# A change to a kernel

A Trainium2 kernel in raw Bass. Each change is traced through the code before it is run; then its result is given, and at the end why.

## The inputs

From the reference program:

~~~python
kernel_name = 'mk_conv_attn_hybrid_d2_conv_nchw384_r2_b8c695'
~~~

The reference program's inputs, by name, type and shape:

~~~text
x: float32 [8, 192, 32, 32]
L0_conv_q_w: float32 [192, 192]
L0_conv_q_gamma: float32 [192]
L0_conv_q_beta: float32 [192]
L0_conv_q_mean: float32 [192]
L0_conv_q_var: float32 [192]
L0_conv_k_w: float32 [192, 192]
L0_conv_k_gamma: float32 [192]
L0_conv_k_beta: float32 [192]
L0_conv_k_mean: float32 [192]
L0_conv_k_var: float32 [192]
L0_conv_v_w: float32 [192, 192]
L0_conv_v_gamma: float32 [192]
L0_conv_v_beta: float32 [192]
L0_conv_v_mean: float32 [192]
L0_conv_v_var: float32 [192]
L0_conv_p_w: float32 [192, 192]
L0_conv_p_gamma: float32 [192]
L0_conv_p_beta: float32 [192]
L0_conv_p_mean: float32 [192]
L0_conv_p_var: float32 [192]
L1_attn_Wq: float32 [192, 192]
L1_attn_Wk: float32 [192, 192]
L1_attn_Wv: float32 [192, 192]
L1_attn_Wo: float32 [192, 192]
L1_attn_bo: float32 [192]
L1_ffn_gate_w: float32 [192, 4]
L1_ffn_gate_b: float32 [4]
L1_ffn_w1: float32 [4, 192, 768]
L1_ffn_b1: float32 [4, 768]
L1_ffn_w2: float32 [4, 768, 192]
L1_ffn_b2: float32 [4, 192]
~~~

## The kernel

This version passes the check below. Parts that the changes do not touch are left out, as marked.

~~~python
# ... lines 1 to 4 stand in the diff
F32 = mybir.dt.float32
F16 = mybir.dt.float16
BF16 = mybir.dt.bfloat16
ALU = mybir.AluOpType
ACT = mybir.ActivationFunctionType
AX = mybir.AxisListType
B, C, N = 8, 192, 1024
P = 128
CC = C // 2
NT = N // P
QB = 512
NB = N // QB
TB = QB // P
TAIL = C - P
GROUPS = 32
SPIKE_HEADS = 8
HEADS, D = 6, C // 6
PAIRS = HEADS // 2
EXPERTS, HID = 4, 4 * C
HC = HID // P
CHUNKS = EXPERTS * HC
QK_PARTS = 3
# ... lines 27 to 37 left out
MAGIC = 1.5 * 2.0 ** 23
# ... lines 39 to 41 left out
K_ID, K_MKQ, K_MQK, K_GRP, K_BLK = 0, P, 2 * P, 3 * P, 3 * P + CC
K_ROW, K_TIE = 3 * P + 2 * CC, 3 * P + 2 * CC + 1
K_COLS = K_TIE + EXPERTS * EXPERTS
FRONT_STEPS, TAIL_STEPS = 53, 33
M_ITEMS = [(b, t, half, pair) for b in range(NB) for t in range(b * TB, (b + 1) * TB)
           for half in range(b + 1) for pair in range(PAIRS)]
E_ITEMS = [(b, pair, kc) for b in range(NB) for pair in range(PAIRS) for kc in range((b + 1) * TB)]
NM, NE = len(M_ITEMS), len(E_ITEMS)
# ... lines 50 to 54 left out
TAIL_AT = ({"wo": 18.5, "residual": 18.5, "norm": 22.5, "turn": 25.5, "high": 26.5, "low": 26.5, "scores": 29.5,
# ... lines 56 to 74 stand in the diff
        self.due = next(part, None)
    def until(self, step):
        while self.due is not None and self.due <= step:
            self.due = next(self.part, None)
    def finish(self):
        while self.due is not None:
            self.due = next(self.part, None)
class Count:
    def __init__(self):
        self.n = 0
    def more(self, n):
        self.n += n
        return self.n
def run_ends():
    return [j for j, (b, pair, kc) in enumerate(E_ITEMS) if kc == (b + 1) * TB - 1]
def build(nc, x_ch, x_tok, consts, w_conv, bn, w_in, w_out, b1, b2, gate_b, out):
    with ExitStack() as ctx:
# ... lines 92 to 98 left out
        def at(s, img, n):
            return img * per_image[s.name] + n
# ... lines 101 to 108 left out
        group = kst[0:CC, K_GRP:K_GRP + CC]
# ... lines 110 to 125 left out
        tmp = sb("tmp", [P, NT * 2 * C], F32)
        xs = sb("xs", [CC + 1, 2, N], F16)
        ai = xs
        kv32 = sb("kv32", [CC, 2, CC], F32)
# ... lines 130 to 139 left out
        qk = qk_all[:, :].rearrange("p (half j n) -> p half j n", half=2, j=QK_PARTS)
# ... lines 141 to 147 left out
        kvi = as16[:, 0:NT * 2 * C].rearrange("p (t c) -> p t c", t=NT)
        qi = as16[0:CC, 2 * NT * C:2 * NT * C + 2 * N].rearrange("p (c n) -> p c n", c=2)
# ... lines 150 to 163 left out
        gn_s = sb("gn_s", [CC, 2], F32)
        gn_d = sb("gn_d", [CC, 2, 4], F32)
        gn_v = sb("gn_v", [CC, 2], F32)
        gn_m = sb("gn_m", [CC, 2], F32)
        gn_b = sb("gn_b", [CC, 2], F32)
        g_st = [sb("g_var", [CC, 2], F32), sb("g_pow", [CC, 2], F32), sb("g_tmp", [CC, 2], F32)]
# ... lines 170 to 201 left out
        ps = ctx.enter_context(nc.psum_tensor("ps", [P, 8, QB], F32))
# ... lines 203 to 212 left out
        bn_ps = sem("bn_ps")
# ... lines 214 to 217 left out
        front_step = sem("front_step", FRONT_STEPS)
        gn_rhs = sem("gn_rhs", 2)
        gn_ps = sem("gn_ps", 2)
        var_ready = sem("var_ready", 2)
# ... lines 222 to 224 left out
        xs_ready = sem("xs_ready", 2)
        q_ps = sem("q_ps", 2 * NB)
        q_relu = sem("q_relu", 2 * NB)
        kv_ps = sem("kv_ps", NT)
        kv_relu = sem("kv_relu", NT)
        q_int = sem("q_int", NB)
        kv_int = sem("kv_int", NT // 2)
# ... lines 232 to 234 left out
        a_int = sem("a_int", NB)
# ... lines 236 to 243 left out
        qk_lo = sem("qk_lo", QK_PARTS * NB)
# ... lines 245 to 255 left out
        e_done = sem("e_done", NE)
        pv_done = sem("pv_done", NE)
        rden_ready = sem("rden_ready", NORM_STEPS * NB * PAIRS)
        o_done = sem("o_done", NB * PAIRS)
# ... lines 260 to 268 left out
        gate_used = sem("gate_used", NB)
# ... lines 270 to 276 left out
        y_used = sem("y_used", NB * EXPERTS)
# ... lines 278 to 288 left out
# ... lines 289 to 297 stand in the diff
                for b in range(NB):
                    tok = slice(b * QB, (b + 1) * QB)
                    sp.wait_ge(qk_hi, at(qk_hi, img, QK_PARTS * (b + 1)))
                    sp.wait_ge(qk_lo, at(qk_lo, img, QK_PARTS * (b + 1)))
# ... lines 302 to 323 left out
            def load_later(i):
                sp.wait_ge(stage_lo, 4 if i == 0 else len(pieces) + i)
# ... lines 326 to 336 stand in the diff
            def project(dst, high, low, cols, tok, tokens_stationary):
                for n, (w, a, c) in enumerate(((win_h, high, 0), (win_l, high, 0), (win_h, low, 0),
# ... lines 339 to 357 left out
            def scores(img, j):
# ... lines 359 to 366 left out
                for a in range(2):
# ... lines 368 to 373 left out
                    if diagonal:
                        for keys in HALVES:
# ... lines 376 to 427 stand in the diff
                                           qi[:, m, b * QB:(b + 1) * QB], start=(n == 0), stop=(n == 1))
# ... lines 429 to 435 stand in the diff
                        mm = pe.matmul(ps[:, 4 + t // 2, (t % 2) * C:(t % 2 + 1) * C],
                                       ai[0:rows, c, t * P:(t + 1) * P], w[0:rows, c, 3 * C:4 * C],
                                       start=(n == 0), stop=(n == 3))
# ... lines 439 to 450 stand in the diff
                    project(ps[:, 4 + i % 4, :], ah, al, slice(COL_QK + j * P, COL_QK + (j + 1) * P),
# ... lines 452 to 458 stand in the diff
                                 slice(COL_V, COL_V + C), slice(t * P, (t + 1) * P), True)
# ... lines 460 to 466 stand in the diff
                    if i == NM // 3:
# ... lines 468 to 493 left out
            def tail(img, b, later):
                when, bank = TAIL_AT[b], 2 + 2 * b
# ... lines 496 to 501 stand in the diff
                    tok = slice(t * P, (t + 1) * P)
                    pe.matmul(dst, o32[:, 0, tok], wo32[:, 0, :], start=True, stop=False)
# ... lines 504 to 516 left out
            def attend(img, later):
                def weigh(j):
                    b, pair, kc = E_ITEMS[j]
                    run = b * PAIRS + pair
                    bank = PV_BANK[run]
                    q0 = max(0, kc - b * TB) * P
                    last = kc == (b + 1) * TB - 1
                    if kc == 0:
                        if run >= 2:
                            pe.wait_ge(o_done, at(o_done, img, run - 1))
                        elif later:
                            pe.wait_ge(h_act, at(h_act, img, 0))
                    pe.wait_ge(e_done, at(e_done, img, j + 1))
                    for a in range(2):
                        mm = pe.matmul(ps[a * 2 * D:(a + 1) * 2 * D, bank, q0:QB],
                                       v32[:, kc * PAIRS + pair, a * D:(a + 2) * D],
# ... lines 533 to 538 stand in the diff
                    if j == 3:
                        if later:
                            pe.wait_ge(y_used, at(y_used, img, 0))
# ... lines 542 to 547 stand in the diff
                def hidden(i):
                    b, n = divmod(i, CHUNKS)
                    if i == 0:
                        pe.wait_ge(o_done, at(o_done, img, NB * PAIRS - 1))
# ... lines 552 to 584 left out
                for i in range(NB * CHUNKS + F_LAG):
# ... lines 586 to 593 left out
# ... lines 594 to 602 stand in the diff
                    for c in range(2):
                        mm = pe.transpose(ps[0:CC + 1, p, n * C + c * CC:n * C + (c + 1) * CC],
# ... lines 605 to 613 stand in the diff
            attend(0, False)
            pe.wait_ge(stage_lo, n_pieces)
            for img in range(B - 1):
                experts(img, Aside(front(img + 1, True)))
                attend(img + 1, True)
# ... lines 619 to 667 stand in the diff
                    act.wait_ge(v_ps, at(v_ps, img, t // 2 + 1))
                    act.activation(v32_heads[:, t * PAIRS:(t + 2) * PAIRS, 0:3:2, :],
# ... lines 670 to 676 stand in the diff
# ... lines 677 to 688 left out
            def high_of_piece(i):
                kind, c0, w = later_pieces[i]
                act.wait_ge(stage_in[1], 16 * (len(pieces) // 2 + i + 1))
                act.activation(wout_h_flat[:, c0:c0 + w], stage[:, 1, 0:w], ACT.Copy, scale=W_SCALE)\
# ... lines 693 to 698 stand in the diff
                    bank = 4 + 2 * (j % 2)
                    scale = float(1 / (A_SCALE * A_SCALE * np.sqrt(D)))
                    if j == 3 and previous is not None:
                        act.wait_ge(h_lo, at(h_lo, img, 0))
                    if j >= N_P32:
                        act.wait_ge(pv_done, at(pv_done, img, j - N_P32 + 1))
                    act.activation(p32[j % N_P32][:, :, q0:QB], ps[:, bank:bank + 2, q0:QB],
                                   ACT.Exp, scale=scale).then_inc(e_done, 1)
                    if j == 4 and previous is not None:
                        store(previous, 1)
                    if previous is None and j in LATER_AT:
# ... lines 710 to 715 stand in the diff
                aside = Aside(tail(img, 1))
                for i in range(NB * CHUNKS):
                    n = i % CHUNKS
                    act.wait_ge(h_ps, at(h_ps, img, i + 1))
                    if i == 0:
                        act.wait_ge(pv_done, at(pv_done, img, NE))
                    if i >= N_H:
                        act.wait_ge(h_lo, at(h_lo, img, i - N_H + 1))
                    act.activation(h32[:, i % N_H, :], ps[:, H_BANK[i], :], ACT.Gelu,
                                   scale=1 / (U_SCALE * W_SCALE), bias=b1_sb[:, n:n + 1])\
                       .then_inc(h_act, 1)
                    if i >= N_H:
                        act.wait_ge(f2_done, at(f2_done, img, i - N_H + 1))
                    elif i == 0 and img == 0:
                        act.wait_ge(stage_lo, n_pieces)
                    act.wait_ge(h_act, at(h_act, img, i + 1))
                    act.activation(h_h[:, i % N_H, :], h32[:, i % N_H, :], ACT.Copy, scale=A_SCALE)\
                       .then_inc(h_hi, 1)
                    aside.until(i)
                    following.until(i)
                    if i == CHUNKS + 4:
                        store(img, 0)
                following.finish()
# ... lines 739 to 741 left out
            for dst, src in ((b1_sb[:, :], b1), (b2_st[:, :], b2), (gb_sb[:, :, :], gate_b),
                             (wo32[:, :, :], w_out[:, CHUNKS * C:].rearrange("p (k c) -> p k c", k=2))):
# ... lines 744 to 750 stand in the diff
                dst = {"head": win_h, "tail": win_t, "out": wout_h_flat}[kind][:, c0:c0 + w]
                act.activation(dst, src, ACT.Copy, scale=W_SCALE).then_inc(stage_hi, 1)
# ... lines 753 to 764 left out
        def _(pool):
# ... lines 766 to 774 left out
            def group_power(img):
                pool.wait_ge(var_ready, at(var_ready, img, 1))
                nc.gpsimd.tensor_tensor(g_st[1][:, :], g_st[0][:, :], minus_half[0:CC, 0:2], ALU.pow)\
                  .then_inc(pow_done, 1)
# ... lines 779 to 792 left out
            def attend(img):
                pool.wait_ge(var_ready, at(var_ready, img, 2))
                nc.gpsimd.tensor_tensor(norm1.pow[:, :], norm1.var[:, :], minus_half[:, 0:NT], ALU.pow)\
                  .then_inc(pow_done, 1)
                spread_keys(img)
                def power_of_tail(b):
# ... lines 799 to 804 stand in the diff
# ... lines 805 to 808 left out
# ... lines 809 to 815 stand in the diff
        @block.vector
        def _(dve):
# ... lines 818 to 842 left out
            def normalized_block(norm, img, src, b, tiles, step, steps, signal):
                for n, t in zip(tiles, range(b * TB, (b + 1) * TB)):
                    V.tensor_scalar(u[:, t, 0:C], src[:, t, :], norm.mean[:, n:n + 1],
                                    norm.rstd[:, n:n + 1], ALU.subtract, ALU.mult).then_inc(step, 1)
# ... lines 847 to 855 stand in the diff
                        V.bn_stats(gn_st[:, c, s, :], xc[:, c, s * 512:(s + 1) * 512]).then_inc(front_step, 1)
# ... lines 857 to 865 stand in the diff
                dve.wait_ge(front_step, at(front_step, img, steps.more(1)))
                V.tensor_tensor(gn_d[:, :, :], gn_d[:, :, :], gn_d[:, :, :], ALU.mult).then_inc(front_step, 1)
                dve.wait_ge(front_step, at(front_step, img, steps.more(1)))
                V.scalar_tensor_tensor(out=gn_d[:, :, :], in0=part[:, :, :, 2], scalar=4 / N,
# ... lines 870 to 908 stand in the diff
                dve.wait_ge(front_step, at(front_step, img, steps.more(1)))
# ... lines 910 to 916 stand in the diff
                    dve.wait_ge(front_step, at(front_step, img, steps.more(1)))
                    V.tensor_scalar(ai[0:CC, :, b * QB:(b + 1) * QB], tx[:, :, b * QB:(b + 1) * QB],
# ... lines 919 to 925 stand in the diff
                    ins = V.scalar_tensor_tensor(
                        out=t1[:, 2 * i:2 * i + 2, :],
                        in0=ps[:, 4 + i, 0:2 * C].rearrange("p (t c) -> p t c", t=2), scalar=1 / SPIKE_SCALE,
# ... lines 929 to 947 stand in the diff
                                           in1=ah[:, :, b * QB:(b + 1) * QB], op0=ALU.mult,
# ... lines 949 to 962 stand in the diff
# ... lines 963 to 980 left out
            def tail(img, b, later):
# ... lines 982 to 1055 left out
                V.scalar_tensor_tensor(out=gate[:, tiles, :], in0=gpr[:, :, :],
                                       scalar=1 / (A_SCALE * W_SCALE),
                                       in1=gt2[:, :, None].broadcast_to(each),
# ... lines 1059 to 1065 stand in the diff
                    bank = PV_BANK[run]
# ... lines 1067 to 1078 left out
                    else:
# ... lines 1080 to 1082 left out
                        for a in range(2):
                            row, h = 3 * a * D, (2 * pair + a) % 4
                            ins = V.tensor_tensor(o32[h * D:(h + 1) * D, pair // 2, :],
# ... lines 1086 to 1091 stand in the diff
                    if run < len(ends) and j >= ends[run] + 3:
# ... lines 1093 to 1095 left out
                    if not later and j - 2 in LATER_AT:
                        i = LATER_AT.index(j - 2)
                        kind, c0, w = later_pieces[i]
                        dve.wait_ge(stage_hi, len(pieces) + i + 1)
# ... lines 1100 to 1105 stand in the diff
                    for part in range(NORM_PARTS):
                        normalize(run, part)
            def experts(img, following):
                def add_expert(y):
                    b, e = divmod(y, EXPERTS)
                    dve.wait_ge(f2_done, at(f2_done, img, (y + 1) * HC))
                    for t in range(TB):
                        n = b * TB + t
                        if y and t == 0:
                            dve.wait_ge(y_used, at(y_used, img, y))
                        ins = V.scalar_tensor_tensor(
                            out=acc[:, n, :], in0=ps[:, 2 + t // 2, (t % 2) * C:(t % 2 + 1) * C],
                            scalar=gate[:, n, e:e + 1], in1=acc[:, n, :], op0=ALU.mult, op1=ALU.add)
                    ins.then_inc(y_used, 1)
                aside = Aside(tail(img, 1, True))
                for i in range(NB * CHUNKS + F_LAG):
                    following.until(i - 0.5)
                    if i >= F_LAG and (i - F_LAG) % HC == HC - 1:
                        add_expert((i - F_LAG) // HC)
                    if i < NB * CHUNKS:
                        if i >= N_H:
                            dve.wait_ge(f2_done, at(f2_done, img, i - N_H + 1))
                        s = i % N_H
                        dve.wait_ge(h_hi, at(h_hi, img, i + 1))
                        V.scalar_tensor_tensor(out=h_l[:, s, :], in0=h32[:, s, :], scalar=A_SCALE,
                                               in1=h_h[:, s, :], op0=ALU.mult, op1=ALU.subtract)\
                         .then_inc(h_lo, 1)
                    aside.until(i)
                    following.until(i)
                following.finish()
            setup = Count()
            def step(ins):
                ins.then_inc(setup_dve, 1)
                dve.wait_ge(setup_dve, setup.more(1))
            def newton(y, v, a, into):
# ... lines 1141 to 1150 stand in the diff
            step(V.tensor_tensor(bn_t[:, 2, :], bn_t[:, 1, :], bn_st[:, :, 0], ALU.mult))
            step(V.tensor_tensor(bn_t[:, 0, :], bn_t[:, 2, :], bn_st[:, :, 2], ALU.mult))
            V.tensor_tensor(bn_t[:, 3, :], bn_st[:, :, 1], bn_t[:, 0, :], ALU.subtract).then_inc(bn_ready, 1)
# ... lines 1154 to 1164 stand in the diff
                step(V.scalar_tensor_tensor(out=three, in0=three, scalar=W_SCALE, in1=ps[0:CC, 0:3, 0:C],
# ... lines 1166 to 1168 left out
                                 ps[CC:CC + 1, 0:3, C:2 * C], SPIKE_SCALE, None, ALU.mult))
# ... lines 1170 to 1176 stand in the diff
            step(V.tensor_scalar(mask_qk[:, :], kst[:, K_MQK:K_MQK + P], MASKED, None, ALU.mult))
            for n, (kind, c0, w) in enumerate(pieces):
                dve.wait_ge(stage_hi, n + 1)
                rows = slice(TAIL, P) if kind == "tail" else slice(0, P)
                hi = {"head": win_h, "tail": win_t, "out": wout_h_flat}[kind][rows, c0:c0 + w]
                lo = {"head": win_l, "tail": win_t, "out": wout_l_flat}[kind][rows, c0:c0 + w]
# ... lines 1183 to 1199 stand in the diff
# ... lines 1200 to 1253 left out
~~~

## The check

Each version is built for the chip and then run in the instruction-level simulator with its race detector on. The run must end, and the outputs must be finite and agree with the reference within bounds. A version can fail by a data race, a semaphore race, a deadlock, NaN or inf, wrong values, a read of memory that it has not written, or a refusal by the build. The simulator fills memory that was never written with NaN and refuses most reads of bytes that still belong to an earlier tile.

## Change 1, to the kernel above

~~~diff
--- before.py
+++ after.py
@@ -1,4 +1,5 @@
 from contextlib import ExitStack
+from itertools import chain
 import numpy as np
 import concourse.bass as bass
 from concourse import mybir
@@ -56,19 +57,28 @@
             "gate": 29.5, "best": 31.5},
            {"wo": 4, "residual": 4, "norm": 6, "turn": 9, "high": 9, "low": 9, "scores": 10,
             "gate": 10, "best": 13})
-FRONT_AT = {"stats": 3, "sums": 4.5, "sums2": 5.5, "variance": 5.5, "clip": 6, "xs": 8.5,
-            "q": 10.5, "q_int": 11.5, "kv": 12.5, "kv_int": 13, "kvm": 16.5, "kvm_split": 17.5,
+FIRST_AT = {"stats": 3, "sums": 4.5, "sums2": 5.5, "variance": 5.5, "clip": 6, "relu": 7.5, "xs": 8.5,
+            "q": 10.5, "q1": 12.5, "q_int": 11.5, "kv": 12.5, "kv_int": 13, "kvm": 16.5, "kvm_split": 17.5,
             "attn": 18.5, "attn_int": 18.5, "p": 19.5, "residual": 19.5, "norm": 22, "turn": 24,
             "high": 25, "low": 25, "qk": 26, "qk_lo": 26, "v": 30, "maxima": 34.5}
+EARLY_AT = {"stats": 0, "sums": 3, "sums2": 4.5, "variance": 4.5, "clip": 7, "relu": 8, "xs": 9.5}
+FRONT_AT = {"q": 4, "q1": 6, "q_int": 5, "kv": 7, "kv_int": 7.5, "kvm": 11, "kvm_split": 12,
+            "attn": 13, "attn_int": 13, "p": 14, "residual": 14, "norm": 16.5, "turn": 18.5,
+            "high": 19.5, "low": 19.5, "qk": 20.5, "qk_lo": 20.5, "v": 24.5, "maxima": 28.5}
 PIECE_AT = (10, 12, 14, 16, 18)
 LATER_AT = (6, 18)
-PER_CHUNK = 2.75
+PER_CHUNK = 2
 NORM_PARTS = 3
 NORM_STEPS = 4
+GROUP_BANK, KVM_BANK = 2, 6
 PV_BANK = (0, 1, 0, 1, 0, 1)
 H_BANK = (0, 6) + tuple(i % 2 for i in range(2, NB * CHUNKS))
-def maximum_step(i):
-    return FRONT_AT["maxima"] + int(2 * i / PER_CHUNK) / 2
+def maximum_step(when, i):
+    return when["maxima"] + int(2 * i / PER_CHUNK) / 2
+def query_bank(later, b, m):
+    return 6 + m if later else 6 - 2 * b + m
+def key_value_bank(later, t):
+    return 6 + t % 2 if later else 4 + (t + 2) % 4
 class Aside:
     def __init__(self, part):
         self.part = part
@@ -289,9 +299,10 @@
         block = ctx.enter_context(nc.Block())
         @block.sync
         def _(sp):
-            def load(img):
+            def load_channels(img):
                 sp.wait_ge(xs_ready, at(xs_ready, img, 0))
                 sp.dma_start(xc[:, :, :], x_ch[img]).then_inc(x_ch_in, 16)
+            def load_tokens(img):
                 sp.wait_ge(t1_ready, at(t1_ready, img, 0))
                 sp.dma_start(xt[:, :, :], x_tok[img]).then_inc(x_tok_in, 16)
             def spread(img):
@@ -326,11 +337,14 @@
                 kind, c0, w = later_pieces[i]
                 sp.dma_start(stage[:, 1, 0:w], w_out[:, c0:c0 + w]).then_inc(stage_in[1], 16)
             load_later(0)
+            load_channels(1)
             for img in range(B - 1):
                 spread(img)
                 if img == 0:
                     load_later(1)
-                load(img + 1)
+                load_tokens(img + 1)
+                if img + 2 < B:
+                    load_channels(img + 2)
             spread(B - 1)
         @block.tensor
         def _(pe):
@@ -376,52 +390,61 @@
                             mm = pe.matmul(ps[keys, bank, q0:q0 + P], identb[:, keys],
                                            mask_kq[:, :], start=False, stop=True)
                 mm.then_inc(e_ps, 1)
+            def early(img, when):
+                yield when["sums"]
+                pe.wait_ge(gn_rhs, at(gn_rhs, img, 1))
+                if img > 1:
+                    pe.wait_ge(y_used, at(y_used, img - 1, 0))
+                pe.matmul(ps[0:CC, GROUP_BANK, 0:2], group, gn_s[:, :], start=True, stop=True)\
+                  .then_inc(gn_ps, 1)
+                yield when["sums2"]
+                pe.wait_ge(gn_rhs, at(gn_rhs, img, 2))
+                pe.matmul(ps[0:CC, GROUP_BANK, 2:4], group, gn_v[:, :], start=True, stop=True)\
+                  .then_inc(gn_ps, 1)
             def front(img, later):
-                yield FRONT_AT["sums"]
-                pe.wait_ge(gn_rhs, at(gn_rhs, img, 1))
-                if later:
-                    pe.wait_ge(e_done, at(e_done, img, 0))
-                pe.matmul(ps[0:CC, 7, 0:2], group, gn_s[:, :], start=True, stop=True)\
-                  .then_inc(gn_ps, 1)
-                yield FRONT_AT["sums2"]
-                pe.wait_ge(gn_rhs, at(gn_rhs, img, 2))
-                pe.matmul(ps[0:CC, 7, 2:4], group, gn_v[:, :], start=True, stop=True)\
-                  .then_inc(gn_ps, 1)
+                when = FRONT_AT if later else FIRST_AT
                 for b in range(NB):
-                    yield FRONT_AT["q"] + 2 * b
+                    yield when["q1" if b else "q"]
                     if b == 0:
                         pe.wait_ge(xs_ready, at(xs_ready, img, 2))
+                        if later:
+                            pe.wait_ge(e_done, at(e_done, img, 0))
                     elif later:
-                        pe.wait_ge(gate_used, at(gate_used, img, 0))
+                        pe.wait_ge(q_relu, at(q_relu, img, 2))
                     for m in range(2):
                         for n, (w, c) in enumerate(((wc_h, 0), (wc_l, 0), (wc_h, 1), (wc_l, 1))):
-                            mm = pe.matmul(ps[0:CC, 6 - 2 * b + m, :], w[0:CC, c, m * CC:(m + 1) * CC],
+                            mm = pe.matmul(ps[0:CC, query_bank(later, b, m), :], w[0:CC, c, m * CC:(m + 1) * CC],
                                            xs[0:CC, c, b * QB:(b + 1) * QB], start=(n == 0), stop=(n == 3))
                         mm.then_inc(q_ps, 1)
                 for t in range(NT):
                     if t % 2 == 0:
-                        yield FRONT_AT["kv"] + t // 2
-                    if t < 4:
+                        yield when["kv"] + t // 2
+                    if later:
+                        pe.wait_ge(*((q_relu, at(q_relu, img, t + 3)) if t < 2 else
+                                     (kv_relu, at(kv_relu, img, t - 1))))
+                    elif t < 4:
                         pe.wait_ge(q_relu, at(q_relu, img, t + 1))
                     else:
                         pe.wait_ge(kv_relu, at(kv_relu, img, t - 3))
                     for n, (w, c) in enumerate(((wc_h, 0), (wc_l, 0), (wc_h, 1), (wc_l, 1))):
                         rows = CC + 1 if c == 0 else CC
-                        mm = pe.matmul(ps[:, 4 + (t + 2) % 4, 0:2 * C], xs[0:rows, c, t * P:(t + 1) * P],
+                        mm = pe.matmul(ps[:, key_value_bank(later, t), 0:2 * C], xs[0:rows, c, t * P:(t + 1) * P],
                                        w[0:rows, c, C:3 * C], start=(n == 0), stop=(n == 3))
                     mm.then_inc(kv_ps, 1)
-                yield FRONT_AT["kvm"] + 0.5
+                yield when["kvm"] + 0.5
                 pe.wait_ge(kv_int, at(kv_int, img, NT // 2))
                 for m in range(2):
                     for t in range(NT):
-                        mm = pe.matmul(ps[0:CC, 4, m * CC:(m + 1) * CC], kvi[:, t, m * CC:(m + 1) * CC],
+                        mm = pe.matmul(ps[0:CC, KVM_BANK, m * CC:(m + 1) * CC], kvi[:, t, m * CC:(m + 1) * CC],
                                        kvi[:, t, C + m * CC:C + (m + 1) * CC],
                                        start=(t == 0), stop=(t == NT - 1))
                 mm.then_inc(kvm_ps, 1)
                 for b in range(NB):
-                    yield FRONT_AT["attn"] + b
+                    yield when["attn"] + b
                     pe.wait_ge(kv_split, at(kv_split, img, 1))
                     pe.wait_ge(q_int, at(q_int, img, b + 1))
+                    if b == 0 and later:
+                        pe.wait_ge(gate_used, at(gate_used, img, 0))
                     for m in range(2):
                         for n, w in enumerate((kv_h, kv_l)):
                             mm = pe.matmul(ps[0:CC, 4 + 2 * b + m, :], w[:, m, :],
@@ -429,7 +452,7 @@
                     mm.then_inc(at_ps, 1)
                 for t in range(NT):
                     if t % TB == 0:
-                        yield FRONT_AT["p"] + t // TB
+                        yield when["p"] + t // TB
                         pe.wait_ge(a_int, at(a_int, img, t // TB + 1))
                     for n, (w, c) in enumerate(((wc_h, 0), (wc_l, 0), (wc_h, 1), (wc_l, 1))):
                         rows = CC + 1 if c == 0 else CC
@@ -439,12 +462,12 @@
                     if t % 2:
                         mm.then_inc(p_ps, 1)
                 for b in range(NB):
-                    yield FRONT_AT["turn"] + b + 0.5
+                    yield when["turn"] + b + 0.5
                     pe.wait_ge(a_ready, at(a_ready, img, b + 1))
                     transpose_block(b, 4 + 2 * b).then_inc(a_tr, 1)
                 for i in range(QK_PARTS * NB):
                     b, j = divmod(i, QK_PARTS)
-                    yield FRONT_AT["qk"] + i // 2 + (0.5 if i % 2 else 0)
+                    yield when["qk"] + i // 2 + (0.5 if i % 2 else 0)
                     pe.wait_ge(al_done, at(al_done, img, 1 if i < 2 else 2))
                     if i >= 4:
                         pe.wait_ge(qk_lo, at(qk_lo, img, i - 3))
@@ -452,7 +475,7 @@
                             slice(b * QB, (b + 1) * QB), False).then_inc(qk_ps, 1)
                 for t in range(NT):
                     if t % 4 == 0:
-                        yield FRONT_AT["v"] + t // 4
+                        yield when["v"] + t // 4
                     if t % 2 == 0:
                         pe.wait_ge(qk_lo, at(qk_lo, img, min(5 + t // 2, QK_PARTS * NB)))
                     mm = project(ps[:, 4 + t // 2, (t % 2) * C:(t % 2 + 1) * C], ah, al,
@@ -460,7 +483,7 @@
                     if t % 2:
                         mm.then_inc(v_ps, 1)
                 for i, (b, t, half, pair) in enumerate(M_ITEMS):
-                    yield maximum_step(i)
+                    yield maximum_step(when, i)
                     if i == 0:
                         pe.wait_ge(heads_in[0], at(heads_in[0], img, whole(heads_in[0])))
                         pe.wait_ge(keys_in[0], at(keys_in[0], img, whole(keys_in[0])))
@@ -496,6 +519,8 @@
                 yield when["wo"]
                 if b:
                     pe.wait_ge(e_done, at(e_done, img, NE))
+                elif img + 1 < B:
+                    pe.wait_ge(var_ready, at(var_ready, img + 1, 1))
                 pe.wait_ge(o_done, at(o_done, img, (b + 1) * PAIRS))
                 for t in range(TB):
                     dst = ps[:, bank + t // 2, (t % 2) * C:(t % 2 + 1) * C]
@@ -533,6 +558,7 @@
                                        p32[j % N_P32][:, a, q0:QB], start=(kc == 0), stop=last)
                     mm.then_inc(pv_done, 1)
                 aside = Aside(tail(img, 0, later))
+                following = Aside(early(img + 1, EARLY_AT) if img + 1 < B else iter(()))
                 for j in range(NE + PV_LAG):
                     if 2 <= j < NE:
                         scores(img, j)
@@ -542,6 +568,7 @@
                         maximum_rows(img, 1, 3)
                     if j >= PV_LAG:
                         weigh(j - PV_LAG)
+                    following.until(j)
                     aside.until(j)
                 aside.finish()
             def experts(img, following):
@@ -594,9 +621,9 @@
                     aside.until(i)
                     following.until(i)
                 following.finish()
-            first = Aside(front(0, False))
+            first = Aside(chain(early(0, FIRST_AT), front(0, False)))
             pe.wait_ge(small_in, 16 * n_small)
-            first.until(FRONT_AT["sums"])
+            first.until(FIRST_AT["sums"])
             pe.wait_ge(bn_ready, 2)
             for what, n in ((bn_t[:, 2, :], 0), (bn_t[:, 3, :], 1)):
                 for p in range(3):
@@ -605,9 +632,9 @@
                                           what[:, 4 * c + 1 + p:4 * c + 2 + p].broadcast_to([CC, CC + 1]),
                                           ident[0:CC, 0:CC])
             mm.then_inc(bn_ps, 1)
-            first.until(FRONT_AT["sums2"])
+            first.until(FIRST_AT["sums2"])
             pe.wait_ge(consts_ready, 1)
-            first.until(FRONT_AT["turn"])
+            first.until(FIRST_AT["turn"])
             pe.wait_ge(stage_lo, len(pieces))
             first.finish()
             pe.wait_ge(b2_ready, 1)
@@ -619,49 +646,53 @@
             experts(B - 1, Aside(iter(())))
         @block.scalar
         def _(act):
+            tx = tmp[0:CC, 0:2 * N].rearrange("p (c n) -> p c n", c=2)
             def rows_of_maxima(img, b, bank):
                 act.wait_ge(mrow_ps, at(mrow_ps, img, b + 1))
                 act.activation(mrow[:, b * QB:(b + 1) * QB], ps[0:2 * HEADS, bank, :], ACT.Copy)\
                    .then_inc(mrow_done, 1)
-            def front(img, later):
-                yield FRONT_AT["xs"] - 1
+            def early(img, when):
+                yield when["relu"]
                 act.wait_ge(gn_ready, at(gn_ready, img, 1))
-                if later:
-                    act.wait_ge(o_done, at(o_done, img, 0))
-                tx = tmp[0:CC, 0:2 * N].rearrange("p (c n) -> p c n", c=2)
+                if img:
+                    act.wait_ge(a_int, at(a_int, img, 0))
                 for c in range(2):
-                    yield FRONT_AT["xs"] - 1 + c
+                    yield when["relu"] + c
                     act.activation(tx[:, c, :], xc[:, c, :], ACT.Relu, scale=g_rstd[:, c:c + 1],
                                    bias=gn_b[:, c:c + 1]).then_inc(x_relu, 1)
+            def front(img, later):
+                when = FRONT_AT if later else FIRST_AT
                 for i in range(2 * NB):
                     b, m = divmod(i, 2)
                     if m == 0:
-                        yield FRONT_AT["q"] + 2 * b
+                        yield when["q1" if b else "q"]
                     act.wait_ge(q_ps, at(q_ps, img, i + 1))
-                    act.activation(tx[:, m, b * QB:(b + 1) * QB], ps[0:CC, 6 - 2 * b + m, :], ACT.Relu,
+                    act.activation(tx[:, m, b * QB:(b + 1) * QB], ps[0:CC, query_bank(later, b, m), :], ACT.Relu,
                                    scale=q_sb[:, m, 0:1], bias=q_sb[:, m, 1:2]).then_inc(q_relu, 1)
                 for t in range(NT):
                     if t % 2 == 0:
-                        yield FRONT_AT["kv"] + t // 2
+                        yield when["kv"] + t // 2
                     if t == 0:
                         act.wait_ge(q_int, at(q_int, img, NB))
+                        if later:
+                            act.wait_ge(o_done, at(o_done, img, 0))
                     act.wait_ge(kv_ps, at(kv_ps, img, t + 1))
-                    act.activation(tmp[:, t * 2 * C:(t + 1) * 2 * C], ps[:, 4 + (t + 2) % 4, 0:2 * C],
+                    act.activation(tmp[:, t * 2 * C:(t + 1) * 2 * C], ps[:, key_value_bank(later, t), 0:2 * C],
                                    ACT.Relu, scale=1 / SPIKE_SCALE).then_inc(kv_relu, 1)
                 for b in range(NB):
-                    yield FRONT_AT["high"] + b
+                    yield when["high"] + b
                     act.wait_ge(a_tr, at(a_tr, img, b + 1))
                     act.activation(ah[:, :, b * QB:(b + 1) * QB], ps[:, 4 + 2 * b:6 + 2 * b, :],
                                    ACT.Copy, scale=U_SCALE).then_inc(ah_done, 1)
                 for i in range(QK_PARTS * NB):
                     b, j = divmod(i, QK_PARTS)
-                    yield FRONT_AT["qk"] + (i + 1) // 2
+                    yield when["qk"] + (i + 1) // 2
                     act.wait_ge(qk_ps, at(qk_ps, img, i + 1))
                     act.activation(qk[:, 0, j, b * QB:(b + 1) * QB], ps[:, 4 + i % 4, :], ACT.Copy,
                                    scale=A_SCALE / (U_SCALE * W_SCALE)).then_inc(qk_hi, 1)
                 for t in range(0, NT, 2):
                     if t % 4 == 0:
-                        yield FRONT_AT["v"] + t // 4
+                        yield when["v"] + t // 4
                     if t == 0:
                         if later:
                             act.wait_ge(pv_done, at(pv_done, img, 0))
@@ -670,7 +701,7 @@
                                    ps[:, 4 + t // 2, 0:2 * C].rearrange("p (g a d) -> p g a d", a=2, d=D),
                                    ACT.Copy,
                                    scale=A_SCALE / (U_SCALE * W_SCALE)).then_inc(v_hi, 1)
-                yield maximum_step(NM // 2 - 1)
+                yield maximum_step(when, NM // 2 - 1)
                 rows_of_maxima(img, 0, 4)
             def store(img, b):
                 act.wait_ge(y_used, at(y_used, img, (b + 1) * EXPERTS))
@@ -693,6 +724,7 @@
                    .then_inc(stage_hi, 1)
             def attend(img, previous=None):
                 aside = Aside(tail(img, 0))
+                following = Aside(early(img + 1, EARLY_AT) if img + 1 < B else iter(()))
                 for j, (b, pair, kc) in enumerate(E_ITEMS):
                     act.wait_ge(e_ps, at(e_ps, img, j + 1))
                     q0 = max(0, kc - b * TB) * P
@@ -710,6 +742,7 @@
                         high_of_piece(LATER_AT.index(j))
                     if j == 3:
                         rows_of_maxima(img, 1, 3)
+                    following.until(j)
                     aside.until(j)
                 aside.finish()
             def experts(img, following):
@@ -744,7 +777,7 @@
                 act.dma_start(dst, src).then_inc(late_in, 16)
             act.wait_ge(setup_dve, 1)
             act.activation(bn_t[:, 1, :], bn_t[:, 0, :], ACT.Sqrt).then_inc(setup_act, 1)
-            first = Aside(front(0, False))
+            first = Aside(chain(early(0, FIRST_AT), front(0, False)))
             for n, (kind, c0, w) in enumerate(pieces):
                 act.wait_ge(stage_in[n % 2], 16 * (n // 2 + 1))
                 src = stage[:, n % 2, 0:w]
@@ -799,6 +832,8 @@
                     pool.wait_ge(var2_ready, at(var2_ready, img, b + 1))
                     nc.gpsimd.tensor_tensor(norm2.pow[:, :], norm2.var[:, :], minus_half[:, 0:TB], ALU.pow)\
                       .then_inc(pow2_done, 1)
+                if img + 1 < B:
+                    group_power(img + 1)
                 power_of_tail(0)
                 pool.wait_ge(pow2_done, at(pow2_done, img, 1))
                 power_of_tail(1)
@@ -809,7 +844,6 @@
             group_power(0)
             for img in range(B - 1):
                 attend(img)
-                group_power(img + 1)
                 gate_exp_of_block_1(img)
             attend(B - 1)
             gate_exp_of_block_1(B - 1)
@@ -847,9 +881,13 @@
                 dve.wait_ge(step, at(step, img, steps.more(TB)))
                 V.tensor_copy(u[:, b * TB:(b + 1) * TB, C:], u[:, b * TB:(b + 1) * TB, P:C])\
                  .then_inc(signal, 1)
-            def front(img, later):
-                steps = Count()
-                yield FRONT_AT["stats"]
+            tx = tmp[0:CC, 0:2 * N].rearrange("p (c n) -> p c n", c=2)
+            def spike(img, steps, dst, t, signal):
+                V.tensor_scalar(t, t, 4.0, MAGIC, ALU.min, ALU.add).then_inc(front_step, 1)
+                dve.wait_ge(front_step, at(front_step, img, steps.more(1)))
+                V.tensor_scalar(dst, t, MAGIC, None, ALU.subtract).then_inc(signal, 1)
+            def early(img, when, steps):
+                yield when["stats"]
                 dve.wait_ge(x_ch_in, at(x_ch_in, img, 16))
                 for c in range(2):
                     for s in range(2):
@@ -857,9 +895,9 @@
                 dve.wait_ge(front_step, at(front_step, img, steps.more(4)))
                 part = gn_st[:, :, :, :].rearrange("p c s (o k) -> p c (s o) k", o=2)
                 V.tensor_reduce(gn_s[:, :], part[:, :, :, 1], AX.X, ALU.add).then_inc(gn_rhs, 1)
-                yield FRONT_AT["sums"]
+                yield when["sums"]
                 dve.wait_ge(gn_ps, at(gn_ps, img, 1))
-                V.tensor_scalar(gn_m[:, :], ps[0:CC, 7, 0:2], 1 / 4, None, ALU.mult).then_inc(front_step, 1)
+                V.tensor_scalar(gn_m[:, :], ps[0:CC, GROUP_BANK, 0:2], 1 / 4, None, ALU.mult).then_inc(front_step, 1)
                 dve.wait_ge(front_step, at(front_step, img, steps.more(1)))
                 V.tensor_tensor(gn_d[:, :, :], part[:, :, :, 1],
                                 gn_m[:, :, None].broadcast_to([CC, 2, 4]), ALU.subtract).then_inc(front_step, 1)
@@ -870,39 +908,36 @@
                                        in1=gn_d[:, :, :], op0=ALU.mult, op1=ALU.add).then_inc(front_step, 1)
                 dve.wait_ge(front_step, at(front_step, img, steps.more(1)))
                 V.tensor_reduce(gn_v[:, :], gn_d[:, :, :], AX.X, ALU.add).then_inc(gn_rhs, 1)
-                yield FRONT_AT["variance"]
+                yield when["variance"]
                 dve.wait_ge(gn_ps, at(gn_ps, img, 2))
-                V.tensor_scalar(g_st[0][:, :], ps[0:CC, 7, 2:4], 1 / 4, 1e-5, ALU.mult, ALU.add)\
+                V.tensor_scalar(g_st[0][:, :], ps[0:CC, GROUP_BANK, 2:4], 1 / 4, 1e-5, ALU.mult, ALU.add)\
                  .then_inc(var_ready, 1)
-                yield FRONT_AT["clip"]
+                yield when["clip"]
                 dve.wait_ge(pow_done, at(pow_done, img, 1))
                 refine(img, g_st[0][:, :], g_st[1][:, :], g_st[2][:, :], g_rstd[:, :], front_step, steps)
                 V.scalar_tensor_tensor(out=gn_b[:, :], in0=gn_m[:, :], scalar=-1.0, in1=g_rstd[:, :],
                                        op0=ALU.mult, op1=ALU.mult).then_inc(gn_ready, 1)
-                tx = tmp[0:CC, 0:2 * N].rearrange("p (c n) -> p c n", c=2)
-                def spike(dst, t, signal):
-                    V.tensor_scalar(t, t, 4.0, MAGIC, ALU.min, ALU.add).then_inc(front_step, 1)
-                    dve.wait_ge(front_step, at(front_step, img, steps.more(1)))
-                    V.tensor_scalar(dst, t, MAGIC, None, ALU.subtract).then_inc(signal, 1)
                 for c in range(2):
-                    yield FRONT_AT["xs"] + c
+                    yield when["xs"] + c
                     dve.wait_ge(x_relu, at(x_relu, img, c + 1))
-                    spike(xs[0:CC, c, :], tx[:, c, :], xs_ready)
+                    spike(img, steps, xs[0:CC, c, :], tx[:, c, :], xs_ready)
+            def front(img, later, steps):
+                when = FRONT_AT if later else FIRST_AT
                 for b in range(NB):
-                    yield FRONT_AT["q_int"] + 2 * b
+                    yield when["q_int"] + b * (when["q1"] - when["q"])
                     if b == 0:
                         if later:
                             dve.wait_ge(pv_done, at(pv_done, img, 0))
                     dve.wait_ge(q_relu, at(q_relu, img, 2 * b + 2))
-                    spike(qi[:, :, b * QB:(b + 1) * QB], tx[:, :, b * QB:(b + 1) * QB], q_int)
+                    spike(img, steps, qi[:, :, b * QB:(b + 1) * QB], tx[:, :, b * QB:(b + 1) * QB], q_int)
                 for i in range(NT // 2):
-                    yield FRONT_AT["kv_int"] + i
+                    yield when["kv_int"] + i
                     dve.wait_ge(kv_relu, at(kv_relu, img, 2 * i + 2))
-                    spike(kvi[:, 2 * i:2 * i + 2, :].rearrange("p t c -> p (t c)"),
+                    spike(img, steps, kvi[:, 2 * i:2 * i + 2, :].rearrange("p t c -> p (t c)"),
                           tmp[:, i * 4 * C:(i + 1) * 4 * C], kv_int)
-                yield FRONT_AT["kvm_split"]
+                yield when["kvm_split"]
                 dve.wait_ge(kvm_ps, at(kvm_ps, img, 1))
-                V.tensor_tensor(kv32[:, :, :], ps[0:CC, 4, 0:C].rearrange("p (m e) -> p m e", m=2),
+                V.tensor_tensor(kv32[:, :, :], ps[0:CC, KVM_BANK, 0:C].rearrange("p (m e) -> p m e", m=2),
                                 block_diag[:, None, :].broadcast_to([CC, 2, CC]), ALU.mult).then_inc(front_step, 1)
                 dve.wait_ge(front_step, at(front_step, img, steps.more(1)))
                 V.tensor_copy(kv_h[:, :, :], kv32[:, :, :]).then_inc(front_step, 1)
@@ -910,7 +945,7 @@
                 V.tensor_tensor(kv_l[:, :, :], kv32[:, :, :], kv_h[:, :, :], ALU.subtract)\
                  .then_inc(kv_split, 1)
                 for b in range(NB):
-                    yield FRONT_AT["attn_int"] + b
+                    yield when["attn_int"] + b
                     dve.wait_ge(at_ps, at(at_ps, img, b + 1))
                     V.tensor_scalar(tx[:, :, b * QB:(b + 1) * QB], ps[0:CC, 4 + 2 * b:6 + 2 * b, :],
                                     SPIKE_ATTN, 4.0, ALU.mult, ALU.min).then_inc(front_step, 1)
@@ -919,7 +954,7 @@
                                     MAGIC, MAGIC, ALU.add, ALU.subtract).then_inc(a_int, 1)
                 for i in range(NT // 2):
                     if i % 2 == 0:
-                        yield FRONT_AT["residual"] + i // 2
+                        yield when["residual"] + i // 2
                     if i == 0:
                         dve.wait_ge(x_tok_in, at(x_tok_in, img, 16))
                     dve.wait_ge(p_ps, at(p_ps, img, i + 1))
@@ -929,19 +964,19 @@
                         in1=xt[:, 2 * i:2 * i + 2, :], op0=ALU.mult, op1=ALU.add)
                 ins.then_inc(t1_ready, 1)
                 dve.wait_ge(t1_ready, at(t1_ready, img, 1))
-                yield FRONT_AT["residual"] + 2
+                yield when["residual"] + 2
                 norm_statistics(norm1, img, t1, range(NT), front_step, steps, var_ready)
-                yield FRONT_AT["norm"]
+                yield when["norm"]
                 dve.wait_ge(pow_done, at(pow_done, img, 2))
                 refine(img, norm1.var[:, :], norm1.pow[:, :], norm1.tmp[:, :], norm1.rstd[:, :],
                        front_step, steps)
                 if later:
                     dve.wait_ge(u_tr, at(u_tr, img, 0))
                 for b in range(NB):
-                    yield FRONT_AT["norm"] + b
+                    yield when["norm"] + b
                     normalized_block(norm1, img, t1, b, range(b * TB, (b + 1) * TB), front_step, steps, a_ready)
                 for b in range(NB):
-                    yield FRONT_AT["low"] + b
+                    yield when["low"] + b
                     dve.wait_ge(ah_done, at(ah_done, img, b + 1))
                     V.scalar_tensor_tensor(out=al[:, :, b * QB:(b + 1) * QB],
                                            in0=ps[:, 4 + 2 * b:6 + 2 * b, :], scalar=U_SCALE,
@@ -949,14 +984,14 @@
                                            op1=ALU.subtract).then_inc(al_done, 1)
                 for i in range(QK_PARTS * NB):
                     b, j = divmod(i, QK_PARTS)
-                    yield FRONT_AT["qk_lo"] + (i + 1) // 2
+                    yield when["qk_lo"] + (i + 1) // 2
                     tok = slice(b * QB, (b + 1) * QB)
                     dve.wait_ge(qk_hi, at(qk_hi, img, i + 1))
                     V.scalar_tensor_tensor(out=qk[:, 1, j, tok], in0=ps[:, 4 + i % 4, :],
                                            scalar=A_SCALE / (U_SCALE * W_SCALE), in1=qk[:, 0, j, tok],
                                            op0=ALU.mult, op1=ALU.subtract).then_inc(qk_lo, 1)
                 for i, (b, t, half, pair) in enumerate(M_ITEMS):
-                    yield maximum_step(i)
+                    yield maximum_step(when, i)
                     dve.wait_ge(m_ps, at(m_ps, img, i + 1))
                     width = (t % TB + 1) * P if half == b else QB
                     bank = 4 + 2 * (i % 2)
@@ -1059,7 +1094,7 @@
                                        op0=ALU.mult, op1=ALU.mult).then_inc(tail_step, 1)
                 dve.wait_ge(tail_step, at(tail_step, img, steps.more(1)))
                 assert steps.n == (b + 1) * TAIL_STEPS, steps.n
-            def attend(img, later):
+            def attend(img, later, steps):
                 def normalize(run, part):
                     b, pair = divmod(run, PAIRS)
                     dve.wait_ge(pv_done, at(pv_done, img, run_ends()[run] + 1))
@@ -1086,6 +1121,7 @@
                                                   ps[row:row + D, bank, :], rden[row:row + D, :], ALU.mult)
                         ins.then_inc(o_done, 1)
                 aside = Aside(tail(img, 0, later))
+                following = Aside(early(img + 1, EARLY_AT, steps) if img + 1 < B else iter(()))
                 ends = run_ends()
                 run = 0
                 for j in range(NE):
@@ -1100,6 +1136,7 @@
                         V.scalar_tensor_tensor(out=wout_l_flat[:, c0:c0 + w], in0=stage[:, 1, 0:w], scalar=W_SCALE,
                                                in1=wout_h_flat[:, c0:c0 + w], op0=ALU.mult, op1=ALU.subtract)\
                          .then_inc(stage_lo, 1)
+                    following.until(j)
                     aside.until(j)
                 aside.finish()
                 for run in range(run, len(ends)):
@@ -1141,10 +1178,11 @@
                 step(V.tensor_tensor(a, y, y, ALU.mult))
                 step(V.scalar_tensor_tensor(out=a, in0=a, scalar=-0.5, in1=v, op0=ALU.mult, op1=ALU.mult))
                 step(V.scalar_tensor_tensor(out=into, in0=a, scalar=1.5, in1=y, op0=ALU.add, op1=ALU.mult))
-            first = Aside(front(0, False))
+            steps = Count()
+            first = Aside(chain(early(0, FIRST_AT, steps), front(0, False, steps)))
             dve.wait_ge(rows_in, 16 * n_rows)
             step(V.tensor_scalar(bn_t[:, 0, :], bn_st[:, :, 3], 1e-5, None, ALU.add))
-            first.until(FRONT_AT["stats"])
+            first.until(FIRST_AT["stats"])
             dve.wait_ge(setup_act, 1)
             step(V.reciprocal(bn_t[:, 1, :], bn_t[:, 1, :]))
             newton(bn_t[:, 1, :], bn_t[:, 0, :], bn_t[:, 2, :], bn_t[:, 1, :])
@@ -1154,11 +1192,11 @@
             dve.wait_ge(bn_ready, 1)
             V.tensor_copy(q_sb[:, :, 1], bn_t[:, 3, 0:8:4]).then_inc(bn_ready, 1)
             step(V.tensor_scalar(q_sb[:, :, 0], bn_t[:, 2, 0:8:4], 1 / SPIKE_SCALE, None, ALU.mult))
-            first.until(FRONT_AT["sums"])
+            first.until(FIRST_AT["sums"])
             dve.wait_ge(small_in, 16 * n_small)
             for c in range(2):
                 step(V.tensor_scalar(wc[0:CC, c, 0:C], wc[0:CC, c, 0:C], W_SCALE, None, ALU.mult))
-            first.until(FRONT_AT["clip"])
+            first.until(FIRST_AT["clip"])
             dve.wait_ge(bn_ps, 1)
             for c in range(2):
                 three = wc[0:CC, c, C:].rearrange("p (k n) -> p k n", k=3)
@@ -1170,7 +1208,7 @@
             step(V.tensor_copy(wc_h[:, :, :], wc))
             step(V.tensor_tensor(wc_l[:, :, :], wc, wc_h[:, :, :], ALU.subtract))
             V.memset(gate[:, :, :], 0.0).then_inc(consts_ready, 1)
-            first.until(FRONT_AT["xs"] + 1)
+            first.until(FIRST_AT["xs"] + 1)
             step(V.tensor_copy(ident16[:, :], ident))
             step(V.tensor_copy(identb[:, :], ident))
             step(V.tensor_scalar(mask_kq[:, :], kst[:, K_MKQ:K_MKQ + P], MASKED, None, ALU.mult))
@@ -1183,17 +1221,19 @@
                 V.scalar_tensor_tensor(out=lo, in0=stage[rows, n % 2, 0:w], scalar=W_SCALE, in1=hi,
                                        op0=ALU.mult, op1=ALU.subtract).then_inc(stage_lo, 1)
                 first.until(PIECE_AT[n])
-            first.until(FRONT_AT["maxima"] - 0.5)
+            first.until(FIRST_AT["maxima"] - 0.5)
             dve.wait_ge(late_in, 16 * n_late)
             step(V.tensor_scalar(b2_t[:, :], b2_st[:, :], W_SCALE, None, ALU.mult))
             step(V.tensor_scalar(b2_st[:, :], b2_st[:, :], W_SCALE, None, ALU.mult))
             step(V.tensor_scalar(b2_t[:, :], b2_t[:, :], kst[0:2, K_ROW:K_ROW + 1], None, ALU.mult))
             V.tensor_tensor(b2_sb[0:2, :], b2_st[:, :], b2_t[:, :], ALU.subtract).then_inc(b2_ready, 1)
             first.finish()
-            attend(0, False)
+            steps = Count()
+            attend(0, False, steps)
             for img in range(B - 1):
-                experts(img, Aside(front(img + 1, True)))
-                attend(img + 1, True)
+                experts(img, Aside(front(img + 1, True, steps)))
+                steps = Count()
+                attend(img + 1, True, steps)
             experts(B - 1, Aside(iter(())))
 def constants():
     k = np.zeros((P, K_COLS), np.float32)
~~~

### Trace

1. The hunks, in order.
   - Imports and tables: `chain` is added. `FRONT_AT` splits into `FIRST_AT`, `EARLY_AT` and `FRONT_AT`. `PER_CHUNK` becomes 2. `GROUP_BANK, KVM_BANK = 2, 6` and two bank functions are added.
   - Sync: `load` splits into `load_channels` (`xc`, waits `xs_ready`) and `load_tokens` (`xt`, waits `t1_ready`).
   - Tensor: the group sums move into `early`, from bank 7 to bank 2. `front` gets new banks for q, kv and kvm. `tail` gains a wait on `var_ready`. `attend` runs `early(img + 1)`. Setup chains `early` and `front`.
   - Scalar: relu into `tmp` moves to `early`, with a wait on `a_int`. The `o_done` wait moves to kv.
   - Pool: `group_power(img + 1)` moves into `attend`.
   - Vector: statistics, sums, variance, clip and xs move into `early`. The `steps` counter is passed in. The sums are read from bank 2.

2. Sync loads. `load_channels(1)` waits `xs_ready` at(1, 0), which is 2, so both halves of image 0's `xs` have been written. The second DVE spike follows `x_relu`, so the statistics and both ACT relus have read `xc` by then. In the loop, `load_channels(img + 2)` waits for image img+1's pair in the same way; the last load is `load_channels(7)`, at img = 5. `xt` keeps its `t1_ready` wait. This closes on `sp.wait_ge(xs_ready, at(xs_ready, img, 0))`.

3. Step counting. For image 0, one `Count` spans `early(0, FIRST_AT, steps)` and `front(0, False, steps)`. `attend(0, False, steps)` takes a fresh one for image 1's `early`, and `experts(0, ... front(1, True, steps))` continues with it before the next `steps = Count()`. One counter therefore covers one image's steps, in the same program order as before. The total of 53 is undisturbed, because `spike` still takes one step per call.

4. Power on Pool. `group_power(1)` now runs inside `attend(0)`, after image 0's norm1 power. It needs `var_ready` at(1, 1), which DVE increments at `when["variance"]` = 4.5 in `attend(0)`. DVE then waits `pow_done` at(1, 1) at 7. Before `group_power(1)` Pool waits only on `var_ready` at(0, 2) and the key spread, both produced before DVE reaches this point. No cycle appears in the printed lines.

5. Does `early(img + 1)` meet another user of bank 2 in the steady state? For image 2, `pe.wait_ge(y_used, at(y_used, 1, 0))` covers image 0's eight expert adds, which read banks 2 and 3. After that, the tail for block 0 uses bank 2 + 2*0 = 2, and the new `pe.wait_ge(var_ready, at(var_ready, img + 1, 1))` holds it until DVE has read `ps[0:CC, GROUP_BANK, 2:4]`. Scores use banks 4 to 7, weighted values use 0 and 1, and the maxima rows at j = 3 use bank 3. The steady state is ordered for this bank.

6. q and kv with `later`. q for b = 0 uses banks 6 and 7, and so does b = 1, which waits `q_relu` at(img, 2). kv at t = 0 uses bank 6 after `q_relu` 3; t = 1 uses bank 7 after `q_relu` 4; t = 2 waits `kv_relu` 1; t = 7 waits `kv_relu` 6. Each bank is drained by ACT before it is rewritten. The kvm product uses bank 6 after all the `kv_int` increments. These close. `H_BANK[1]` is also 6, at hidden chunk 1; its reader is the GELU on ACT, and the next write of bank 6 is q at 4, which waits only `e_done` and `xs_ready`. The q matmuls follow hidden chunk 1 on PE, but whether PE has also waited for its GELU by then rests partly on the omitted lines of `hidden`. The point stays unsettled.

7. Setup of image 0, where bank 2 is new. On PE, `first.until(FIRST_AT["sums"])` waits `gn_rhs` 1 and issues the matmul into `ps[0:CC, 2, 0:2]`, which raises `gn_ps` to 1. The generator then stops at `sums2` (5.5). PE next waits `bn_ready` 2 and runs `for p in range(3):` with `pe.transpose(ps[0:CC + 1, p, n * C + c * CC:...`. With p = 2, n = 0, c = 0 the output is bank 2, partitions 0 to 96, columns 0 to 95. Those columns include 0:2, which hold the group sums. Before the change the sums were in bank 7, which these transposes do not touch.

8. Has DVE read the sums before those transposes? On DVE, `first.until(FIRST_AT["stats"])` runs only the statistics and stops at `sums`. The two `bn_ready` increments come next, the second on `V.tensor_copy(q_sb[:, :, 1], ...)`. Only afterwards does `first.until(FIRST_AT["sums"])` wait `gn_ps` 1 and read `ps[0:CC, GROUP_BANK, 0:2]` into `gn_m`. So the `bn_ready` value that releases the transposes is reached before the read is issued.

9. Could some other semaphore order the pair? The first increment DVE makes for PE after its read is `gn_rhs` 2, and PE waits for that in `first.until(FIRST_AT["sums2"])`, which follows the transposes. In the other direction, DVE waits `bn_ps` 1 only after `first.until(FIRST_AT["clip"])`, well after the read. Neither side is held for the other. TensorE writes bank 2 at partitions 0 to 96 while VectorE may be reading the same bytes there. The Trainium skill's PSUM page calls two engines on one bank and quadrant a collision that must be guarded with a semaphore, so even disjoint columns would not help.

10. Is there also a value fault on every schedule? After the transposes PE issues the second group matmul into `ps[0:CC, 2, 2:4]`. DVE later reads `ps[0:CC, 0:3, 0:C]` as the batch-norm scales, after the clip. Columns 2 and 3 of bank 2 then hold group variance sums in place of the transposed scales, so two columns of the third weight block would be scaled wrongly. That shows only in the compared outputs, while the unordered pair of step 9 is met earlier, during setup.

11. Weighing. The rearranged steady state mostly holds together on the waits that are printed. The setup does not: moving the group sums to bank 2 places them under the transposes of the batch-norm rows, with a DVE read that nothing orders against them. The lack of ordering is in the program itself and so holds on every schedule, and the race detector should report it in the first moments of the run. The clobbered scale columns would give wrong values if the run continued. The forecast is a data race on PSUM bank 2 between the TensorE transposes and the VectorE read for `gn_m`.

Verdict before the run: it fails with a data race (chance of passing: 4 in 100).

### Result

The version failed with a data race.

~~~text
PsumBankConflict: PSUM bank conflict (core 0): DVE READ(ps) and the earlier PE WRITE(ps) both use PSUM bank 2, partitions 0-31, and nothing orders them: the earlier instruction is PE instruction #13 and engine DVE is only synchronized with PE instructions through #1.
Prior Instruction I-447 :  PE Matmult out=[dt.float32@ps_set+1312:[[4096, 97], [1, 96]]] in=[dt.float32@kst_set:[[593, 96], [1, 96]], dt.float32@bn_t_set+31:[[32, 96], [0, 97]]] start_tensor_calc=True stop_tensor_calc=True is_transpose=True tile_size=(128, 128) tile_position=(0, 0)  update:S[bn_ps]++1
Current Instruction I-19088 : DVE TensorScalarPtr wait:S[gn_ps]>=1 out=[dt.float32@gn_m_set:[[2, 96], [1, 2]]] in=[dt.float32@ps_set+1024:[[4096, 96], [1, 2]], 0.25] op0=AluOpType.mult reverse0=False op1=AluOpType.bypass reverse1=False apply_transpose=False is_tensor_scalar_addr=False is_scalar_tensor_tensor=False is_tensor_tensor_scan=False negate_second_output=False  update:S[front_step]++1
~~~

## Trying a fix

Step 9 found this race. I-447 is the last transpose, ending at `ps_set+1312`, bank 2; I-19088 reads `ps_set+1024`, columns 0:2 of that bank. Only `gn_ps>=1` orders it. Image 0's sums need a bank outside 0 to 2, which also cures step 10's clobbered scales.

~~~diff
--- before.py
+++ after.py
@@ -71,5 +71,5 @@
 NORM_PARTS = 3
 NORM_STEPS = 4
-GROUP_BANK, KVM_BANK = 2, 6
+GROUP_BANK, KVM_BANK = (7,) + (2,) * (B - 1), 6
 PV_BANK = (0, 1, 0, 1, 0, 1)
 H_BANK = (0, 6) + tuple(i % 2 for i in range(2, NB * CHUNKS))
@@ -396,9 +396,9 @@
                 if img > 1:
                     pe.wait_ge(y_used, at(y_used, img - 1, 0))
-                pe.matmul(ps[0:CC, GROUP_BANK, 0:2], group, gn_s[:, :], start=True, stop=True)\
+                pe.matmul(ps[0:CC, GROUP_BANK[img], 0:2], group, gn_s[:, :], start=True, stop=True)\
                   .then_inc(gn_ps, 1)
                 yield when["sums2"]
                 pe.wait_ge(gn_rhs, at(gn_rhs, img, 2))
-                pe.matmul(ps[0:CC, GROUP_BANK, 2:4], group, gn_v[:, :], start=True, stop=True)\
+                pe.matmul(ps[0:CC, GROUP_BANK[img], 2:4], group, gn_v[:, :], start=True, stop=True)\
                   .then_inc(gn_ps, 1)
             def front(img, later):
@@ -898,5 +898,5 @@
                 yield when["sums"]
                 dve.wait_ge(gn_ps, at(gn_ps, img, 1))
-                V.tensor_scalar(gn_m[:, :], ps[0:CC, GROUP_BANK, 0:2], 1 / 4, None, ALU.mult).then_inc(front_step, 1)
+                V.tensor_scalar(gn_m[:, :], ps[0:CC, GROUP_BANK[img], 0:2], 1 / 4, None, ALU.mult).then_inc(front_step, 1)
                 dve.wait_ge(front_step, at(front_step, img, steps.more(1)))
                 V.tensor_tensor(gn_d[:, :, :], part[:, :, :, 1],
@@ -911,5 +911,5 @@
                 yield when["variance"]
                 dve.wait_ge(gn_ps, at(gn_ps, img, 2))
-                V.tensor_scalar(g_st[0][:, :], ps[0:CC, GROUP_BANK, 2:4], 1 / 4, 1e-5, ALU.mult, ALU.add)\
+                V.tensor_scalar(g_st[0][:, :], ps[0:CC, GROUP_BANK[img], 2:4], 1 / 4, 1e-5, ALU.mult, ALU.add)\
                  .then_inc(var_ready, 1)
                 yield when["clip"]
~~~

Image 0 takes bank 7 again, as in the passing version. Its first query products reach bank 7 only after `xs_ready` 2, which follows both reads of the sums. Later images keep bank 2 and the early schedule. No count, space or wait changes. The risk is a second fault in the steady state that the setup race hid: the reuse of bank 6 after `H_BANK[1]`, or buffers sharing space with `tmp` in left-out lines. Chance of passing: 77 in 100.

The patched version passed the check.

The run confirms that image 0's bank 7 removes the reported fault and that the simulator finds none behind it; the patched version was not run on a chip. This is a cure: no wait is added, and later images keep bank 2 and the early schedule. The text before the patch says "ending at `ps_set+1312`", but 1312 is where the last transpose's output starts. The forecast's second risk, buffers sharing space with `tmp`, guessed at left-out lines.

## Why change 1 failed

The deciding rule, from the message and the Trainium skill's PSUM page, is that two engines on one bank and quadrant need a semaphore between them. `gn_ps` 1 orders only the sums before their read; it says nothing of the later transposes. Before the change the sums' own bank 7 protected these lines, since no transpose of the batch-norm rows reaches it. A chip can be harmed: the skill page gives a `PSUM_COLLISION` with wrong data for an overlap, and transposes that land first lose the sums.

The trace in hindsight. The forecast was right. Steps 7 to 9 decided it, and the message confirms their pair of engines and bank, naming the last transpose. Step 10's second fault follows from the code but was not run alone; the patched version lacks it, since image 0's sums are in bank 7. Step 6 left the GELU read of bank 6 open, resting on omitted lines of `hidden`; the patched version keeps those banks, and its pass shows no objection in the simulator, nothing about the chip. Step 4 relied on the omitted body of `spread_keys`.

To carry over. When a PSUM result moves to another bank, list what uses that bank in the one-time setup as well as in the image loop. For each access by another engine to the same bank and quadrant, look for semaphores that order it against the write and the reads of the moved result. Where the two uses share bytes, check also that neither overwrites the other before its last read, even when one engine makes both writes.
